# A change to a kernel

A Trainium2 kernel in raw Bass. Each change is traced through the code before it is run; then its result is given, and at the end why.

## The inputs

From the reference program:

~~~python
kernel_name = 'mk_lm_tower_d1_tok_ids256_r4_63e016'
~~~

The reference program's inputs, by name, type and shape:

~~~text
x: int32 [8, 512]
L0_tok_E0: float32 [25000, 75]
L0_tok_E1: float32 [25000, 75]
L0_tok_W0: float32 [75, 64]
L0_tok_b0: float32 [64]
L0_tok_W1: float32 [75, 64]
L0_tok_b1: float32 [64]
L0_tok_Wa: float32 [64, 1]
L0_tok_ba: float32 [1]
L0_attn_Q: float32 [8, 32, 64]
L0_attn_K: float32 [8, 32, 64]
L0_attn_VO: float32 [8, 64, 64]
L0_ffn_W1: float32 [64, 256]
L0_ffn_b1: float32 [256]
L0_ffn_Wg: float32 [256, 8]
L0_ffn_bg: float32 [8]
L0_ffn_Wd: float32 [8, 256, 64]
L0_ffn_bd: float32 [8, 64]
~~~

## The kernel

This version passes the check below. Parts that the changes do not touch are left out, as marked.

~~~python
from contextlib import ExitStack
import numpy as np
import concourse.bass as bass
from concourse import mybir
FP32 = mybir.dt.float32
FP32R = mybir.dt.float32r
INT32 = mybir.dt.int32
ALU = mybir.AluOpType
ACT = mybir.ActivationFunctionType
AX = mybir.AxisListType
B, T, C = 8, 512, 64
EMB = 75
H, R = 8, 32
HID, NE = 256, 8
P = 128
J = T // P
HG = P // R
G = H // HG
M = HID // P
NT = H * J
PAIRS = H // 2
PT = 2 * J
GR = 2 * PAIRS
# ... lines 24 to 40 stand in the diff
OTHERS = {
    "gather": -18, "logits": -12, "alpha": -11, "blend": -11, "moments0": -10, "power0": -10, "normal0": -9, "xa": -9,
    "moments1": 10, "power1": 10, "normal1": 11, "route": 15, "out": 20}
OTHERS.update({f"{name}{h}": h - 6 for name in ("stackq", "stackk") for h in range(H)})
OTHERS.update({f"{name}{p}": 2 * p + at for name, at in (("parts", -2), ("shift", -2), ("ctx", 2), ("acc", 3)) for p in range(PAIRS)})
# ... lines 46 to 54 stand in the diff
MOVED.update({(f"ev{j}", B - 2): 4 - j for j in range(J)})
# ... lines 56 to 69 stand in the diff
def lm_tower(nc, tokens, emb, emb_WB, wa_row, ba_col, weights, vo, vo_last, fb1, Wg, bg_bd, WdT, out):
    ctx = ExitStack()
    with ctx:
# ... lines 73 to 76 left out
        def sem(name):
            return ctx.enter_context(nc.semaphore(name))
        ident = sb("ident", [P, P])
# ... lines 80 to 85 left out
        w_hi = sb("w_hi", [P, WCOLS], FP32R)
        w_lo = sb("w_lo", [P, WCOLS], FP32R)
# ... lines 88 to 103 left out
        alpha = sb("alpha", [P, J, 2])
# ... lines 105 to 112 left out
        xt = [sb(f"xt{n}", [P, T], FP32R) for n in range(2)]
# ... lines 114 to 116 left out
        qst = [sb(f"qst{n}", [3 * R + 2, H, T], FP32R) for n in range(2)]
        kst = [sb(f"kst{n}", [3 * R + 2, H, T], FP32R) for n in range(2)]
        neg_max = sb("neg_max", [P, NT])
        shift_s = [sb(f"shift_s{n}", [P, 2, PT], FP32R) for n in range(2)]
# ... lines 121 to 143 left out
        st_ps = [pb(f"st_ps{n}") for n in range(ST_BANKS)]
        ctx_ps = pb("ctx_ps")
        sh_ps = [pb(f"sh_ps{n}") for n in range(SH_BANKS)]
        def bank(name, b):
            if (name, b) in SPARE:
                return (s_ps + st_ps)[SPARE[name, b]]
            return sh_ps[PLACE[name, b] % SH_BANKS]
        emb_loaded, w_loaded, vo_loaded, late_loaded = sem("emb_loaded"), sem("w_loaded"), sem("vo_loaded"), sem("late_loaded")
        w_split, vox_ready, ident_ready, const_ready = sem("w_split"), sem("vox_ready"), sem("ident_ready"), sem("const_ready")
# ... lines 153 to 160 stand in the diff
        var_ready = [sem(f"var_ready{n}") for n in range(2)]
        rstd_ready = [sem(f"rstd_ready{n}") for n in range(2)]
# ... lines 163 to 168 stand in the diff
        st_done, p_done, pv_done, ctx_read = sem("st_done"), sem("p_done"), sem("pv_done"), sem("ctx_read")
        rden_ready, zsum_ready, acc_done = sem("rden_ready"), sem("zsum_ready"), sem("acc_done")
        gate_in, gate_exp, coef_ready = sem("gate_in"), sem("gate_exp"), sem("coef_ready")
        res_ready, out_stored = sem("res_ready"), [sem(f"out_stored{n}") for n in range(2)]
        mix_step, tail_step, tail_mixed = sem("mix_step"), sem("tail_step"), sem("tail_mixed")
        bias_ready = sem("bias_ready")
        link_sem = {name: sem(f"link_{name}") for name in LINKS}
        STACK = 6 * 16
        block = ctx.enter_context(nc.Block())
        def at_least(eng, sema, value):
            if value > 0:
                eng.wait_ge(sema, value)
        def stack_rows(eng, b, h, dst, src, slot, part):
# ... lines 182 to 187 stand in the diff
        def stack_queries(eng, b, h):
            stack_free(eng, b, h)
            eng.wait_ge(high_ready[f"q{h // HG}"], b + 1)
            stack_rows(eng, b, h, qst, raw_q, 0, 0)
            stack_rows(eng, b, h, qst, raw_q, 2, 0)
            eng.wait_ge(emptied[f"q{h // HG}"], b + 1)
            stack_rows(eng, b, h, qst, raw_q, 1, 1)
        def stack_keys(eng, b, h):
            stack_free(eng, b, h)
            eng.wait_ge(high_ready[f"k{h // HG}"], b + 1)
            stack_rows(eng, b, h, kst, raw_k, 0, 0)
            stack_rows(eng, b, h, kst, raw_k, 1, 0)
            eng.wait_ge(emptied[f"k{h // HG}"], b + 1)
            stack_rows(eng, b, h, kst, raw_k, 2, 1)
        def store_shift(sp, b, p):
            sp.wait_ge(emptied[f"row{p}"], b + 1)
# ... lines 204 to 209 left out
        def store_out(sp, b):
# ... lines 211 to 213 left out
            else:
                sp.wait_ge(res_ready, J * (b + 1))
            sp.dma_start(out[b, :, :].rearrange("(p j) c -> p (j c)", j=J), res[b % 2][:, :, :].rearrange("p j c -> p (j c)")).then_inc(out_stored[b % 2], 16)
        @block.sync
        def _(sp):
            sp.dma_start(idx[:, 0, :], tokens[0, :].rearrange("(p j) -> p j", j=J)).then_inc(idx_loaded, 16)
            sp.dma_start(emb_w[:, :, 0:C], emb_WB).then_inc(emb_loaded, 16)
            sp.dma_start(wa[:, :], wa_row.to_broadcast([EMB + 1, C])).then_inc(emb_loaded, 16)
            sp.dma_start(ba[:, :], ba_col).then_inc(emb_loaded, 16)
            for half_ in range(2):
                sp.dma_start(w_raw[half_ * C:(half_ + 1) * C, :], weights).then_inc(w_loaded, 16)
            sp.dma_start(idx[:, 1:B, :], tokens[1:B, :].rearrange("b (p j) -> p b j", j=J)).then_inc(idx_rest, 16)
            sp.dma_start(vo_raw[:, :, :], vo).then_inc(vo_loaded, 16)
            for half_ in range(2):
                sp.dma_start(vo_base[half_ * C:(half_ + 1) * C, :, :].rearrange("d p c -> d (p c)"), vo_last[half_:half_ + 1, :].to_broadcast([C, PAIRS * C])).then_inc(vo_loaded, 16)
            sp.dma_start(fb1_s[:, :], fb1).then_inc(late_loaded, 16)
            sp.dma_start(wg[:, :, :], Wg.rearrange("(m p) e -> p m e", p=P)).then_inc(late_loaded, 16)
# ... lines 231 to 244 stand in the diff
                        if b > 0:
                            store_shift(sp, b, p)
                for b in due(s, "out"):
                    store_out(sp, b)
            for n in range(2):
                sp.wait_ge(out_stored[n], 16 * (B // 2))
        EMB_ALL, W_ALL, VO_ALL, LATE_ALL = 16 * 3, 16 * 2, 16 * 3, 16 * 4
        GP = nc.gpsimd
        def gather(pool, b):
            pool.wait_ge(idx_loaded if b == 0 else idx_rest, 16)
            at_least(pool, filled["e1_t"], b)
            for j in range(J):
                GP.indirect_dma_start(out=rows[b % 2][:, j, :], out_offset=None, in_=emb,
                                      in_offset=bass.IndirectOffsetOnAxis(ap=idx[:, b, j:j + 1], axis=0)
# ... lines 259 to 265 stand in the diff
            w4 = lw[:, :, :].rearrange("p (j n) c -> p j n c", n=2)
            ops.tensor_tensor(h_all[:, b, :, :], w4[:, :, 0, :], w4[:, :, 1, :], ALU.add).then_inc(h_ready, 1)
        def inverse_std(pool, b, n):
            pool.wait_ge(var_ready[n], b + 1)
            GP.tensor_tensor(rstd[n][:, :], var[n][:, :], half[:, :], ALU.pow).then_inc(rstd_ready[n], 1)
        def copy_x(pool, b):
            pool.wait_ge(link_sem["ln1"], LINKS["ln1"] * b + 3)
            at_least(pool, pv_done, NT // 2 * (b - 1))
            GP.tensor_copy(xa[b % 2][:, :, 0:C - 1], sq[0][:, :, 0:C - 1]).then_inc(xa_ready, 1)
        def accumulate_heads(eng, b, p):
            eng.wait_ge(emptied[f"vo{p}0"], b + 1)
            eng.wait_ge(emptied[f"vo{p}1"], b + 1)
            ops = GP if b < B - 1 or p < PAIRS - 1 else nc.vector
            zp = z[p % 2]
            at_least(eng, acc_done, PAIRS * b + p)
            ops.tensor_tensor(zsum[:, :, :], zp[:, :, 0, :], zp[:, :, 1, :], ALU.add).then_inc(zsum_ready, 1)
# ... lines 282 to 309 left out
        def _(pool):
# ... lines 311 to 319 left out
            for s in range(FIRST, LAST):
# ... lines 321 to 327 left out
                for b in due(s, "xa"):
                    copy_x(pool, b)
                    if b == 0:
                        pool.wait_ge(xa_ready, 1)
                        for n in range(2):
                            GP.memset(kst[n][3 * R:3 * R + 2, :, :].bitcast(FP32), -1.0).then_inc(minus_ready, 1)
                            pool.wait_ge(minus_ready, n + 1)
                for p in range(PAIRS):
                    for b in due(s, f"acc{p}"):
# ... lines 337 to 343 stand in the diff
        AC = nc.scalar
        def exp_probs(act, b, t):
            act.wait_ge(st_done, NT * b + t + 1)
            at_least(act, pv_done, NT // 2 * b + t // 2 - P_BUFS // 2 + 1)
            AC.activation(prob[:, t % P_BUFS, :], st_ps[t % ST_BANKS][:, :], ACT.Exp, scale=-1.0).then_inc(p_done, 1)
        def rows_out(act, b, n):
            act.wait_ge(filled[f"e{n}_t"], b + 1)
            at_least(act, filled[f"p{n}"], b)
            AC.activation(rows_t[0:EMB, n, :], bank(f"e{n}_t", b)[0:EMB, :], ACT.Copy).then_inc(emptied[f"e{n}_t"], 1)
        def proj_out(act, b, n):
            act.wait_ge(filled[f"p{n}"], b + 1)
            at_least(act, mixed, b)
            AC.activation(proj_s[:, :, n, :], bank(f"p{n}", b)[:, 0:J * EW].rearrange("p (j c) -> p j c", c=EW), ACT.Copy).then_inc(emptied[f"p{n}"], 1)
        def alpha_weights(act, b):
            act.wait_ge(alpha_in, b + 1)
            AC.activation(alpha[:, :, :], logit[:, :, :], ACT.Exp).then_inc(alpha_exp, 1)
        def x_out(act, b, n):
            name = ("x_t", "x2_t")[n]
            act.wait_ge(filled[name], b + 1)
            if n == 0:
                at_least(act, filled["k1"], b)
            else:
                at_least(act, filled["hid1"], b)
            AC.activation(xt[n][:, :], bank(name, b)[:, :], ACT.Copy).then_inc(emptied[name], 1)
        def split_high(act, b, g, which):
            name = f"{which}{g}"
# ... lines 370 to 381 stand in the diff
        def ctx_out(act, b, p):
            act.wait_ge(pv_done, NT // 2 * b + J * (p + 1))
            if p >= 2:
                act.wait_ge(filled[f"vo{p - 2}1"], b + 1)
            else:
                at_least(act, filled[f"vo{p + 2}1"], b)
            AC.activation(ctx_s[p % 2][:, :], ctx_ps[:, :], ACT.Copy).then_inc(ctx_read, 1)
        def gelu(act, b, m):
            act.wait_ge(filled[f"hid{m}"], b + 1)
            at_least(act, filled["y3"], b - 1)
            AC.activation(hid[b % 2][:, m, :], bank(f"hid{m}", b)[:, :], ACT.Gelu, bias=fb1_s[:, m:m + 1]).then_inc(emptied[f"hid{m}"], 1)
        def copy_experts(act, b, j):
            act.wait_ge(filled[f"y{j}"], b + 1)
            act.wait_ge(res_ready, mixed_before(b - 1, j + 1))
            AC.activation(yb[:, j, :, :].rearrange("p e c -> p (e c)"), bank(f"y{j}", b)[:, :], ACT.Copy).then_inc(emptied[f"y{j}"], 1)
# ... lines 397 to 400 left out
        def _(act):
            act.preload_act_table_set(EXP_LN)
            act.wait_ge(const_ready, 3)
            for s in range(FIRST, LAST):
# ... lines 405 to 407 left out
                for b in due(s, "x_t"):
# ... lines 409 to 413 left out
                for b in due(s, "x2_t"):
                    if b == B - 1:
                        for j in ON_POOL[B - 2]:
# ... lines 417 to 424 stand in the diff
                if s == GR * B - 1:
                    act.preload_act_table_set(GELU)
                for p in range(PAIRS):
                    for b in due(s, f"ctx{p}"):
# ... lines 429 to 449 stand in the diff
                    for m in range(M):
                        gelu(act, b, m)
                    act.preload_act_table_set(EXP_LN)
                for b in due(s, "gate"):
                    gate_weights(act, b)
        def links(dve, name, b, before=0):
            count = [before]
            def link(ins):
                count[0] += 1
                ins.then_inc(link_sem[name], 1)
# ... lines 460 to 463 left out
        V = nc.vector
        def wide(small, n):
            return small.unsqueeze(2).to_broadcast([P, J, n])
# ... lines 467 to 472 stand in the diff
            dve.wait_ge(emptied["p1"], b + 1)
            logits = proj_s[:, :, :, C]
            link(V.tensor_reduce(lmax[:, :], logits, AX.X, ALU.max))
            after()
            at_least(dve, alpha_exp, b)
            V.tensor_tensor(logit[:, :, :], logits, wide(lmax[:, :], 2), ALU.subtract).then_inc(alpha_in, 1)
        def alpha_norm(dve, b):
            link, after = links(dve, "alpha", b, 1)
# ... lines 481 to 485 left out
            V.tensor_tensor(alpha[:, :, :], alpha[:, :, :], wide(lsum[:, :], 2), ALU.mult).then_inc(alpha_ready, 1)
        def source(b, n):
            return h_all[:, b, :, :] if n == 0 else h1[b % 2][:, :, :]
        def moments(dve, b, n):
# ... lines 490 to 494 left out
            for j in range(J):
                last = V.bn_stats(stats[n][:, j, :], source(b, n)[:, j, :])
            link(last)
            after()
            for j in range(J):
                last = V.bn_aggr(mv[n][:, j, :], stats[n][:, j, :])
# ... lines 501 to 503 left out
        def normalise(dve, b, n):
# ... lines 505 to 508 left out
            for j in range(J):
                last = V.tensor_scalar(sq[n][:, j, :], source(b, n)[:, j, :], mv[n][:, j, 0:1], rstd[n][:, j:j + 1], ALU.subtract, ALU.mult)
            link(last)
            after()
            at_least(dve, filled[("x_t", "x2_t")[n]], b)
            link(V.tensor_copy(xs[n][:, :, 0:C], sq[n][:, :, :]))
        def low_part(dve, b, n):
            links(dve, f"ln{n + 1}", b, 4)[1]()
            V.tensor_tensor(xs[n][:, :, C:2 * C], sq[n][:, :, :], xs[n][:, :, 0:C].bitcast(FP32), ALU.subtract).then_inc(xs_ready[n], 1)
# ... lines 518 to 532 stand in the diff
            V.tensor_copy(shift_s[p % 2][:, 0, :], nm).then_inc(high_shift, 1)
            dve.wait_ge(high_shift, PAIRS * b + p + 1)
            V.tensor_tensor(shift_s[p % 2][:, 1, :], nm, shift_s[p % 2][:, 0, :].bitcast(FP32), ALU.subtract).then_inc(shift_ready, 1)
        def normalise_heads(dve, b, p, u):
            name = f"vo{p}{u}"
            dve.wait_ge(filled[name], b + 1)
            ps = bank(name, b)[:, 0:2 * VOW].rearrange("p (c w) -> p c w", w=VOW)
            own = rden[:, 2 * p + u, :, :]
            V.reciprocal(own, ps[:, :, 2 * C:2 * C + 2]).then_inc(rden_ready, 1)
            dve.wait_ge(rden_ready, 2 * (PAIRS * b + p) + u + 1)
            at_least(dve, acc_done, PAIRS * b + p - 1)
            V.tensor_tensor(z[p % 2][:, 2 * u:2 * u + 2, :, :], ps[:, :, 0:2 * C].rearrange("p c (h e) -> p c h e", e=C),
                            own.unsqueeze(3).to_broadcast([P, 2, 2, C]), ALU.mult).then_inc(emptied[name], 1)
        def gate_logits(dve, b):
            link, after = links(dve, "gate", b)
            dve.wait_ge(filled["gate"], b + 1)
# ... lines 549 to 577 left out
        def bias_rows(dve):
# ... lines 579 to 581 left out
            low = bias[BR:2 * BR, :]
            V.tensor_tensor(low, bg_bd_s[BR:2 * BR, NE:], low.bitcast(FP32), ALU.subtract).then_inc(bias_ready, 1)
        def scale_experts(dve, b, j):
            first = (NE - 1) * ON_DVE.index((b, j))
# ... lines 586 to 589 left out
            for e in range(NE):
                if e > 0:
                    dve.wait_ge(tail_step, first + e)
                ins = V.scalar_tensor_tensor(total, bank(f"y{j}", b)[:, e * C:(e + 1) * C], coef[b % 2][:, j, e:e + 1],
# ... lines 594 to 604 left out
        def _(dve):
# ... lines 606 to 609 left out
            V.tensor_tensor(wa_prod[:, :, :], emb_w[:, :, 0:C], wa[:, :].unsqueeze(1).to_broadcast([EMB + 1, 2, C]), ALU.mult).then_inc(wa_ready, 1)
# ... lines 611 to 615 left out
            V.tensor_copy(w_hi[:, :], w_raw[:, :]).then_inc(w_split, 1)
            dve.wait_ge(w_split, 1)
            V.tensor_tensor(w_lo[:, :], w_raw[:, :], w_hi[:, :].bitcast(FP32), ALU.subtract).then_inc(w_split, 1)
            for s in range(FIRST, LAST):
                if 1 in due(s, "normal0"):
# ... lines 621 to 633 stand in the diff
                for p in range(PAIRS):
                    for u in range(2):
# ... lines 636 to 646 stand in the diff
                for b in due(s, "e1_t"):
                    if b == 0:
                        dve.wait_ge(const_ready, 3)
                        dve.wait_ge(filled["e1_t"], 1)
                        V.tensor_copy(rows_t[0:EMB, 1, :], bank("e1_t", 0)[0:EMB, :]).then_inc(emptied["e1_t"], 1)
                        head_values(dve)
                for b in due(s, "route"):
                    rank_tops(dve, b)
                    route(dve, b)
                    if b == B - 2:
                        bias_rows(dve)
# ... lines 658 to 665 stand in the diff
                        low_part(dve, b, 0)
                for b in due(s, "normal1"):
                    normalise(dve, b, 1)
                    low_part(dve, b, 1)
                for b in due(s, "moments1"):
# ... lines 671 to 685 stand in the diff
                        dve.wait_ge(const_ready, 2)
                    if b == B - 1:
                        scale_experts(dve, B - 2, J - 1)
                    gate_logits(dve, b)
                for j in (0, 2, 3):
                    for b in due(s, f"ev{j}"):
                        if b < B - 2:
                            y_out(dve, b, j)
# ... lines 694 to 699 stand in the diff
                if b == B - 1 and name != "y0":
                    pe.wait_ge(emptied[f"y{int(name[1]) - 1}"], b)
                return
            n = PLACE[name, b]
            assert len(claimed) == n
            claimed.append((name, b))
            if n >= SH_BANKS:
                prev, prev_b = CLAIMS[n - SH_BANKS]
                pe.wait_ge(emptied[prev], prev_b + 1)
# ... lines 709 to 724 stand in the diff
        def context(pe, b, m):
            p, c = divmod(m, J)
            if m == 0:
                pe.wait_ge(xa_ready, b + 1)
            if c == 0:
                at_least(pe, ctx_read, PAIRS * b + p)
            pe.wait_ge(p_done, NT * b + 2 * m + 2)
            for d in range(2):
                last = PE.matmul(ctx_ps[d * C:(d + 1) * C, :], xa[b % 2][:, c, :], prob[:, (2 * m + d) % P_BUFS, :],
                                 start=(c == 0), stop=(c == J - 1))
            last.then_inc(pv_done, 1)
        def transposes(pe, name, b, pieces, rows_):
            claim(pe, name, b)
            for j, piece in enumerate(pieces):
                last = PE.transpose(bank(name, b)[0:rows_, j * P:(j + 1) * P], piece, ident[:, :])
            last.then_inc(filled[name], 1)
        def keep_warm(times):
            for _ in range(times):
                PE.matmul(ctx_ps[:, 0:P], ident[:, :], ident[:, :], start=True, stop=True)
        def embed_t(pe, b, n):
            name = f"e{n}_t"
            claim(pe, name, b)
            for j in range(J):
                if n == 0:
                    pe.wait_ge(rows_loaded[j], 16 * (b + 1))
                last = PE.transpose(bank(name, b)[0:EMB, j * P:(j + 1) * P], rows[b % 2][:, j, n * EMB:(n + 1) * EMB], ident[:, :])
# ... lines 751 to 753 left out
        def embed_proj(pe, b, n):
            name = f"p{n}"
            claim(pe, name, b)
            pe.wait_ge(emptied[f"e{n}_t"], b + 1)
            for j in range(J):
                last = PE.matmul(bank(name, b)[:, j * EW:(j + 1) * EW], rows_t[:, n, j * P:(j + 1) * P], emb_w[:, n, :], start=True, stop=True)
            last.then_inc(filled[name], 1)
        def two_pass(out_ap, o, moving):
            PE.matmul(out_ap, w_hi[:, o:o + P], moving, start=True, stop=False)
            return PE.matmul(out_ap, w_lo[:, o:o + P], moving, start=False, stop=True)
        def project_qk(pe, b, g, which):
            name = f"{which}{g}"
            claim(pe, name, b)
            pe.wait_ge(emptied["x_t"], b + 1)
            two_pass(bank(name, b)[:, :], (QO if which == "q" else KO) + g * P, xt[0][:, :]).then_inc(filled[name], 1)
# ... lines 769 to 774 stand in the diff
            pe.wait_ge(ctx_read, PAIRS * b + p + 1)
            for c in range(2):
                q = (2 * u + c) * P
                last = PE.matmul(bank(name, b)[:, c * VOW:(c + 1) * VOW], ctx_s[p % 2][:, q:q + P], vox[:, p, :], start=True, stop=True)
            last.then_inc(filled[name], 1)
        def hidden(pe, b, m):
            name = f"hid{m}"
            claim(pe, name, b)
            pe.wait_ge(emptied["x2_t"], b + 1)
            two_pass(bank(name, b)[:, :], FO + m * P, xt[1][:, :]).then_inc(filled[name], 1)
        def gate(pe, b):
            claim(pe, "gate", b)
            for m in range(M):
                pe.wait_ge(emptied[f"hid{m}"], b + 1)
            for j in range(J):
                for m in range(M):
                    last = PE.matmul(bank("gate", b)[:, j * NE:(j + 1) * NE], hid[b % 2][:, m, j * P:(j + 1) * P], wg[:, m, :],
                                     start=(m == 0), stop=(m == M - 1))
            last.then_inc(filled["gate"], 1)
        def expert_part(pe, b, j, m):
# ... lines 795 to 800 left out
            last = PE.matmul(bank(name, b)[:, :], hid[b % 2][:, m, j * P:(j + 1) * P], wd[:, m, :], start=(m == 0 and b < B - 2), stop=(m == M - 1))
            if m == M - 1:
                last.then_inc(filled[name], 1)
# ... lines 804 to 806 left out
        def next_layer_in(pe, b, n):
            pe.wait_ge(xs_ready[n], b + 1)
            transposes(pe, ("x_t", "x2_t")[n], b, [xs[n][:, j, :].bitcast(FP32) for j in range(J)], P)
        @block.tensor
        def _(pe):
            pe.wait_ge(ident_ready, 2)
            keep_warm(12)
            for s in range(FIRST, LAST):
# ... lines 815 to 827 stand in the diff
                    for b in due(s, f"vo3{u}"):
                        if b == B - 1 and u == 0:
                            expert_part(pe, B - 2, 0, 0)
                        project_out(pe, b, 3, u)
                for b in due(s, "y1"):
                    experts(pe, b, 1)
# ... lines 834 to 839 stand in the diff
                            pe.wait_ge(vox_ready, 5)
                        project_out(pe, b, 0, u)
                for b in due(s, "x2_t"):
                    next_layer_in(pe, b, 1)
                    if b == B - 1:
                        expert_part(pe, B - 2, 3, 0)
                for u in range(2):
                    for b in due(s, f"vo1{u}"):
# ... lines 848 to 893 stand in the diff
                    for b in due(s, f"hid{m}"):
                        hidden(pe, b, m)
                        if b == B - 1 and m == M - 1:
# ... lines 897 to 901 left out
                for b in due(s, "y0"):
# ... lines 903 to 906 left out
def kernel(x, L0_tok_E0, L0_tok_E1, L0_tok_W0, L0_tok_b0, L0_tok_W1, L0_tok_b1, L0_tok_Wa, L0_tok_ba,
           L0_attn_Q, L0_attn_K, L0_attn_VO, L0_ffn_W1, L0_ffn_b1, L0_ffn_Wg, L0_ffn_bg, L0_ffn_Wd, L0_ffn_bd):
    import concourse.bacc as bacc
# ... lines 910 to 915 stand in the diff
        "emb": a(np.concatenate([np.asarray(L0_tok_E0), np.asarray(L0_tok_E1)], axis=1)),
        "emb_WB": a(np.stack([np.concatenate([np.asarray(w), np.asarray(b).reshape(1, C)]) for w, b in ((L0_tok_W0, L0_tok_b0), (L0_tok_W1, L0_tok_b1))], axis=1)),
        "wa_row": a(np.asarray(L0_tok_Wa).reshape(1, C)),
        "ba_col": a(np.concatenate([np.zeros((EMB, 1), np.float32), np.asarray(L0_tok_ba).reshape(1, 1)])),
        "weights": a(np.concatenate(weights, axis=1)),
        "vo": a(VO.transpose(1, 2, 0, 3).reshape(2 * C, PAIRS, C)),
        "vo_last": a(VO[:, :, C - 1, :].transpose(1, 0, 2).reshape(2, PAIRS * C)),
        "fb1": a(np.asarray(L0_ffn_b1).reshape(M, P).T),
# ... lines 924 to 933 left out
~~~

## The check

Each version is built for the chip and then run in the instruction-level simulator with its race detector on. The run must end, and the outputs must be finite and agree with the reference within bounds. A version can fail by a data race, a semaphore race, a deadlock, NaN or inf, wrong values, a read of memory that it has not written, or a refusal by the build. The simulator fills memory that was never written with NaN and refuses most reads of bytes that still belong to an earlier tile. The race detector takes semaphore waits and drains, with what follows from them, as order. Queue order serves between TensorE's matmuls and transposes, except in the row-tile case below; on another engine it does not order a compute instruction's write after an earlier compute instruction's read, whatever the distance. It also counts as data races, when nothing orders them, two engines on one PSUM bank and 32-partition quadrant, reads included; two matmuls from different row tiles of one tiling mode into one bank and quadrant; and two Pool instructions in which different Q7 cores both read or both write the same 16 partitions, the cores being counted from each operand's start partition. A wait on an engine's compute instruction covers its earlier compute instructions. Most reads of SBUF or PSUM bytes last written under another tensor's name are refused, padding included.

## Change 1, to the kernel above

~~~diff
--- before.py
+++ after.py
@@ -24,17 +24,19 @@
 QUAD = NT // GR
 LEAD = 4
 S_BANKS, ST_BANKS, SH_BANKS = 3, 2, 2
+WARM = 1
 P_BUFS = 2 * QUAD
 VOW = 2 * C + 2
 EW = C + 1
 EPS = 1e-5
 EXP_LN = "natural_log_exp_and_others"
 GELU = "gelu_and_others"
-QO, KO, FO, WCOLS = 0, 256, 512, 768
+QO, KO, FO, DO, WCOLS = 0, 256, 512, 768, 960
 FIRST, LAST = -19, GR * B + 15
+FIRST_KEYS = (1, 2)
 BEFORE = (
     ("x_t", -8), ("vo30", 9), ("vo31", 9), ("y1", 16), ("e0_t", -14), ("e1_t", -14), ("vo00", 3), ("vo01", 3),
-    ("x2_t", 12), ("vo10", 5), ("vo11", 5), ("k1", -2), ("vo20", 7), ("vo21", 7))
+    ("p0", -13), ("p1", -13), ("row1", 0), ("x2_t", 12), ("vo10", 5), ("vo11", 5), ("k1", -2), ("vo20", 7), ("vo21", 7))
 BEHIND = (
     ("row1", 0), ("row2", 2), ("q0", -8), ("k0", -8), ("y2", 17), ("y3", 18), ("p0", -13), ("p1", -13),
     ("row3", 4), ("row0", -2), ("q1", -4), ("hid0", 13), ("hid1", 13), ("gate", 14), ("y0", 15))
@@ -46,9 +48,12 @@
 OTHERS.update({f"mix{j}": 16 + j for j in range(J)})
 OTHERS.update({"ev0": 15, "ev1": 16, "ev2": 17, "ev3": 18})
 WHEN = {**dict(BEFORE + BEHIND), **OTHERS}
-MOVED = {("stackq4", 0): -1, ("stackq5", 0): -2, ("q1", 0): -4, ("k1", 0): -5}
-MOVED.update({(name, 1): 5 for name in ("p0", "p1", "logits")})
-MOVED.update({(name, 1): 4 for name in ("e0_t", "e1_t", "alpha", "blend")})
+MOVED = {("q1", 0): -8, ("k1", 0): -2, ("row1", 0): 1, ("parts1", 0): 1, ("shift1", 0): 1}
+MOVED.update({(f"stackk{h}", 0): 2 - h for h in range(H)})
+MOVED.update({(name, 1): 5 for name in ("p0", "p1")})
+MOVED.update({(name, 1): 4 for name in ("logits",)})
+MOVED.update({(name, 1): 3 for name in ("alpha", "blend")})
+MOVED.update({(name, 1): 2 for name in ("e0_t", "e1_t")})
 MOVED.update({(name, 1): 3 for name in ("moments0", "power0", "normal0", "xa")})
 MOVED.update({(name, 1): 2 for name in ("x_t", "q0", "k0")})
 MOVED.update({("y0", B - 2): 2, ("y1", B - 2): 2, ("y2", B - 2): 1})
@@ -56,14 +61,28 @@
 MOVED.update({(f"mix{j}", B - 2): 3 for j in range(J)})
 MOVED.update({(name, B - 1): -1 for name in ("moments1", "power1", "normal1", "x2_t", "hid0", "hid1", "gate", "route")})
 SPARE = {("y0", B - 2): 0, ("y1", B - 2): 1, ("y2", B - 2): 2, ("y3", B - 2): 3,
-         ("y0", B - 1): 4, ("y1", B - 1): 0, ("y2", B - 1): 1, ("y3", B - 1): 2}
+         ("y0", B - 1): 4, ("y1", B - 1): 0, ("y2", B - 1): 1, ("y3", B - 1): 2,
+         ("q1", 0): 3, ("k1", 0): 4}
 ON_POOL = {B - 2: (0, 1, 2), B - 1: ()}
 ON_DVE = ((B - 2, 3), (B - 1, 0), (B - 1, 1), (B - 1, 2), (B - 1, 3))
 BR = 32
+TWICE = ("p0", "p1", "row1")
+EARLY = (("p0", 1), ("p1", 1), ("row1", 0))
 def due(s, name):
     return [b for b in range(B) if GR * b + WHEN[name] + MOVED.get((name, b), 0) == s]
+def due_in(s, name, table):
+    return [b for b in due(s, name) if ((name, b) in EARLY) == (table is BEFORE) or name not in TWICE]
 def claims(s, table):
-    return [(name, b) for name, _ in table for b in due(s, name)]
+    return [(name, b) for name, _ in table for b in due_in(s, name, table)]
+SLOTS = {(-4, 0): 1, (-4, 1): 2, (-4, 2): 1, (-3, 0): 1, (-3, 1): 1, (-3, 2): 1, (-2, 0): 1, (-1, 0): 1}
+SLOTS.update({(s, q): n for s in range(3) for q, n in enumerate((1, 2, 1, 1, 1))})
+SLOTS.update({(s, q): 1 for s in range(3, GR * B) for q in range(4)})
+FIRST_TILE = {}
+for _slot in sorted(SLOTS):
+    FIRST_TILE[_slot] = sum(SLOTS[x] for x in sorted(SLOTS) if x < _slot)
+def tiles(s, q):
+    first = FIRST_TILE.get((s, q), 0)
+    return [divmod(k, NT) for k in range(first, first + SLOTS.get((s, q), 0)) if k < NT * B]
 CLAIMS = [use for s in range(FIRST, LAST) for table in (BEFORE, BEHIND) for use in claims(s, table) if use not in SPARE]
 PLACE = {use: n for n, use in enumerate(CLAIMS)}
 LINKS = {"alpha": 3, "ln1": 4, "ln2": 4, "gate": 7}
@@ -153,8 +172,8 @@
         ones_ready, minus_ready = sem("ones_ready"), sem("minus_ready")
         idx_loaded, idx_rest = sem("idx_loaded"), sem("idx_rest")
         rows_loaded = [sem(f"rows_loaded{j}") for j in range(J)]
-        filled = {name: sem(f"filled_{name}") for name, _ in BEFORE + BEHIND}
-        emptied = {name: sem(f"emptied_{name}") for name, _ in BEFORE + BEHIND}
+        filled = {name: sem(f"filled_{name}") for name in dict(BEFORE + BEHIND)}
+        emptied = {name: sem(f"emptied_{name}") for name in dict(BEFORE + BEHIND)}
         high_ready = {f"{w}{g}": sem(f"high_ready_{w}{g}") for w in "qk" for g in range(G)}
         wa_ready, alpha_in, alpha_exp, alpha_ready = sem("wa_ready"), sem("alpha_in"), sem("alpha_exp"), sem("alpha_ready")
         mixed, h_ready = sem("mixed"), sem("h_ready")
@@ -163,6 +182,8 @@
         xs_ready = [sem(f"xs_ready{n}") for n in range(2)]
         xa_ready = sem("xa_ready")
         stacked = [sem(f"stacked{h}") for h in range(H)]
+        direct_done, direct_high, direct_low = sem("direct_done"), sem("direct_high"), sem("direct_low")
+        first_turned, first_moved = sem("first_turned"), sem("first_moved")
         s_done, max_done = sem("s_done"), sem("max_done")
         high_shift, shift_ready = sem("high_shift"), sem("shift_ready")
         shift_stored = [sem(f"shift_stored{p}") for p in range(PAIRS)]
@@ -182,6 +203,8 @@
             r = (h % HG) * R
             eng.dma_start(dst[b % 2][slot * R:(slot + 1) * R, h, :].bitcast(FP32),
                           src[h // HG][r:r + R, part, :].bitcast(FP32)).then_inc(stacked[h], 16)
+        def stacks(h, n):
+            return STACK * (n if h > 0 else n - 1)
         def stack_free(eng, b, h):
             at_least(eng, st_done, NT * (b - 2) + PT * (h // 2 + 1))
             at_least(eng, s_done, NT * (b - 1) + J * (h + 1))
@@ -231,14 +254,24 @@
             sp.dma_start(bg_bd_s[:, :], bg_bd.to_broadcast([P, NE + NE * C])).then_inc(late_loaded, 16)
             sp.dma_start(wd[:, :, :], WdT.rearrange("(m p) f -> p m f", p=P)).then_inc(late_loaded, 16)
             for s in range(FIRST, LAST):
-                for p in range(PAIRS):
+                if s == -8:
+                    for h in range(1, 6):
+                        stack_queries(sp, 0, h)
+                        if h not in FIRST_KEYS:
+                            stack_keys(sp, 0, h)
+                for p in range(1, PAIRS):
                     if 0 in due(s, f"shift{p}"):
                         store_shift(sp, 0, p)
+                if s == 1:
+                    for h in range(6, H):
+                        stack_queries(sp, 0, h)
+                        stack_keys(sp, 0, h)
                 for h in range(H):
                     for b in due(s, f"stackq{h}"):
-                        stack_queries(sp, b, h)
+                        if b > 0:
+                            stack_queries(sp, b, h)
                     for b in due(s, f"stackk{h}"):
-                        if b > 0 or h > HG:
+                        if b > 0:
                             stack_keys(sp, b, h)
                 for p in range(PAIRS):
                     for b in due(s, f"shift{p}"):
@@ -259,7 +292,7 @@
                                       ).then_inc(rows_loaded[j], 16)
         def mix_embeddings(eng, b):
             eng.wait_ge(alpha_ready, b + 1)
-            ops = GP if b > 1 else nc.vector
+            ops = GP if b > 0 else nc.vector
             aflat = alpha[:, :, :].rearrange("p j n -> p (j n)").unsqueeze(2).to_broadcast([P, 2 * J, C])
             ops.tensor_tensor(lw[:, :, :], proj_s[:, :, :, 0:C].rearrange("p j n c -> p (j n) c"), aflat, ALU.mult).then_inc(mixed, 1)
             eng.wait_ge(mixed, b + 1)
@@ -337,7 +370,7 @@
                         if b < B - 1 or p < PAIRS - 1:
                             accumulate_heads(pool, b, p)
                 for b in due(s, "blend"):
-                    if b > 1:
+                    if b > 0:
                         mix_embeddings(pool, b)
                 for b in due(s, "gather"):
                     gather(pool, b)
@@ -370,12 +403,23 @@
             raw, scale = (raw_q, -1.0 / C ** 0.5) if which == "q" else (raw_k, 1.0)
             act.wait_ge(filled[name], b + 1)
             for h in range(g * HG, (g + 1) * HG):
-                at_least(act, stacked[h], STACK * b)
+                at_least(act, stacked[h], stacks(h, b))
             AC.activation(raw[g][:, 0, :], bank(name, b)[:, :], ACT.Copy, scale=scale).then_inc(high_ready[name], 1)
+        def direct_high_part(act, which):
+            dst, scale = (qst, -1.0 / C ** 0.5) if which == "q" else (kst, 1.0)
+            n = "qk".index(which)
+            act.wait_ge(direct_done, n + 1)
+            AC.activation(dst[0][0:3 * R, 0, :], st_ps[n][0:3 * R, :], ACT.Copy, scale=scale).then_inc(direct_high, 1)
+        def first_shift_out(act):
+            for d in range(2):
+                act.wait_ge(first_turned, d + 1)
+                src = bank("row0", 0) if d == 0 else ctx_ps
+                ins = AC.activation(qst[0][3 * R:3 * R + 2, d, :], src[0:2, :], ACT.Copy)
+                ins.then_inc(first_moved if d else emptied["row0"], 1)
         def row_out(act, b, p):
-            act.wait_ge(filled[f"row{p}"], b + 1)
+            act.wait_ge(filled[f"row{p}"], b + 1 if p else b)
             if p >= 2:
-                act.wait_ge(shift_stored[p - 2], 32 * (b + 1))
+                at_least(act, shift_stored[p - 2], 32 * (b + 1 if p > 2 else b))
             else:
                 at_least(act, shift_stored[p + 2], 32 * b)
             AC.activation(shift_t[p % 2][:, :], bank(f"row{p}", b)[0:2 * PT, 0:P], ACT.Copy).then_inc(emptied[f"row{p}"], 1)
@@ -417,8 +461,14 @@
                             copy_experts(act, B - 2, j)
                     x_out(act, b, 1)
                 for b in due(s, "k1"):
-                    if b > 0:
-                        split_high(act, b, 1, "k")
+                    split_high(act, b, 1, "k")
+                for n in range(2):
+                    if 1 in due(s, f"p{n}"):
+                        proj_out(act, 1, n)
+                if 1 in due(s, "logits"):
+                    alpha_weights(act, 1)
+                if 0 in due(s, "row1"):
+                    row_out(act, 0, 1)
                 if 0 <= s < GR * B:
                     for t in range(2, QUAD):
                         exp_probs(act, s // GR, s % GR * QUAD + t)
@@ -429,21 +479,29 @@
                         ctx_out(act, b, p)
                 for p in range(PAIRS):
                     for b in due(s, f"row{p}"):
-                        row_out(act, b, p)
+                        if b == 0 and p == 0:
+                            first_shift_out(act)
+                        elif (b, p) != (0, 1):
+                            row_out(act, b, p)
                 for b in due(s, "logits"):
-                    alpha_weights(act, b)
+                    if b != 1:
+                        alpha_weights(act, b)
+                for which in "qk":
+                    for b in due(s, f"{which}0"):
+                        if b == 0:
+                            direct_high_part(act, which)
                 for which in "qk":
                     for b in due(s, f"{which}0"):
                         split_high(act, b, 0, which)
                         if b == 0 and which == "k":
-                            for h in range(HG + 1):
+                            for h in FIRST_KEYS:
                                 stack_keys(act, b, h)
                 for b in due(s, "q1"):
-                    if b > 0:
-                        split_high(act, b, 1, "q")
+                    split_high(act, b, 1, "q")
                 for n in range(2):
                     for b in due(s, f"p{n}"):
-                        proj_out(act, b, n)
+                        if b != 1:
+                            proj_out(act, b, n)
                 for b in due(s, "hid0"):
                     if b == 0:
                         act.wait_ge(late_loaded, LATE_ALL)
@@ -467,6 +525,11 @@
         def row_max(dve, b, n):
             dve.wait_ge(s_done, NT * b + n + 1)
             V.tensor_reduce(neg_max[:, n:n + 1], s_ps[(NT * b + n) % S_BANKS][:, :], AX.X, ALU.min).then_inc(max_done, 1)
+        def maxima(dve, s, q):
+            for b, n in tiles(s, q):
+                row_max(dve, b, n)
+                if n % PT == PT - 1:
+                    shift_parts(dve, b, n // PT)
         def logit_offsets(dve, b):
             link, after = links(dve, "alpha", b)
             dve.wait_ge(emptied["p0"], b + 1)
@@ -518,15 +581,20 @@
         def split_low(dve, b, g, which):
             name = f"{which}{g}"
             raw, scale = (raw_q, -1.0 / C ** 0.5) if which == "q" else (raw_k, 1.0)
-            if b == 0 and g == 1:
-                dve.wait_ge(filled[name], 1)
-                V.tensor_scalar(raw[g][:, 0, :], bank(name, b)[:, :], scale, None, ALU.mult).then_inc(high_ready[name], 1)
             dve.wait_ge(high_ready[name], b + 1)
             V.scalar_tensor_tensor(raw[g][:, 1, :], bank(name, b)[:, :], scale, raw[g][:, 0, :].bitcast(FP32), ALU.mult, ALU.subtract).then_inc(emptied[name], 1)
+        def direct_low_part(dve, which):
+            dst, slot, scale = (qst, 1, -1.0 / C ** 0.5) if which == "q" else (kst, 2, 1.0)
+            n = "qk".index(which)
+            low = dst[0][slot * R:(slot + 1) * R, 0, :]
+            dve.wait_ge(direct_high, n + 1)
+            V.scalar_tensor_tensor(low, st_ps[n][slot * R:(slot + 1) * R, :], scale, low.bitcast(FP32), ALU.mult, ALU.subtract).then_inc(direct_low, 1)
         def shift_parts(dve, b, p):
             dve.wait_ge(max_done, NT * b + PT * (p + 1))
-            if p >= 2:
-                dve.wait_ge(filled[f"row{p - 2}"], b + 1)
+            if p == 2 and b == 0:
+                dve.wait_ge(first_turned, 2)
+            elif p >= 2:
+                dve.wait_ge(filled[f"row{p - 2}"], b + 1 if p > 2 else b)
             else:
                 at_least(dve, filled[f"row{p + 2}"], b)
             nm = neg_max[:, PT * p:PT * (p + 1)]
@@ -621,13 +689,9 @@
                     normalise(dve, 1, 0)
                     low_part(dve, 1, 0)
                 for q in range(2):
-                    b, n = divmod(QUAD * (s + LEAD) - 1 + q, NT)
-                    if 0 <= b < B:
-                        row_max(dve, b, n)
-                    if q == 0:
-                        for p in range(PAIRS):
-                            for b in due(s, f"parts{p}"):
-                                shift_parts(dve, b, p)
+                    maxima(dve, s, q)
+                if 1 in due(s, "logits"):
+                    logit_offsets(dve, 1)
                 for b in due(s, "ev1"):
                     if b < B - 2:
                         y_out(dve, b, 1)
@@ -636,11 +700,13 @@
                         for b in due(s, f"vo{p}{u}"):
                             normalise_heads(dve, b, p, u)
                 for b in due(s, "k1"):
-                    split_low(dve, b, 1, "k")
+                    if b > 0:
+                        split_low(dve, b, 1, "k")
                 for q in range(2, QUAD):
-                    b, n = divmod(QUAD * (s + LEAD) - 1 + q, NT)
-                    if 0 <= b < B:
-                        row_max(dve, b, n)
+                    maxima(dve, s, q)
+                if s == -2:
+                    for which in "qk":
+                        split_low(dve, 0, 1, which)
                 for b in due(s, "acc3"):
                     if b == B - 1:
                         accumulate_heads(dve, b, PAIRS - 1)
@@ -658,8 +724,10 @@
                     if b == B - 1:
                         for j in range(J):
                             scale_experts(dve, b, j)
+                maxima(dve, s, QUAD)
                 for b in due(s, "logits"):
-                    logit_offsets(dve, b)
+                    if b != 1:
+                        logit_offsets(dve, b)
                 for b in due(s, "normal0"):
                     if b != 1:
                         normalise(dve, b, 0)
@@ -671,15 +739,19 @@
                     moments(dve, b, 1)
                 for b in due(s, "alpha"):
                     alpha_norm(dve, b)
-                    if b < 2:
+                    if b < 1:
                         mix_embeddings(dve, b)
                 for b in due(s, "moments0"):
                     moments(dve, b, 0)
                 for which in "qk":
+                    if 0 in due(s, f"{which}0"):
+                        direct_low_part(dve, which)
+                for which in "qk":
                     for b in due(s, f"{which}0"):
                         split_low(dve, b, 0, which)
                 for b in due(s, "q1"):
-                    split_low(dve, b, 1, "q")
+                    if b > 0:
+                        split_low(dve, b, 1, "q")
                 for b in due(s, "gate"):
                     if b == 0:
                         dve.wait_ge(late_loaded, LATE_ALL)
@@ -694,6 +766,9 @@
         PE = nc.tensor
         claimed = []
         def claim(pe, name, b):
+            if (name, b) in SPARE and b == 0:
+                pe.wait_ge(direct_low, "qk".index(name[0]) + 1)
+                return
             if (name, b) in SPARE:
                 pe.wait_ge(max_done, NT * B)
                 pe.wait_ge(p_done, NT * B)
@@ -709,16 +784,21 @@
         def scores(pe, b, n):
             h, c = divmod(n, J)
             k = NT * b + n
-            if c == 0:
-                pe.wait_ge(stacked[h], STACK * (b + 1))
+            if k == 0:
+                pe.wait_ge(direct_low, 2)
+            elif c == 0:
+                pe.wait_ge(stacked[h], stacks(h, b + 1))
             at_least(pe, max_done, k - S_BANKS + 1)
             PE.matmul(s_ps[k % S_BANKS][:, :], qst[b % 2][0:3 * R, h, c * P:(c + 1) * P], kst[b % 2][0:3 * R, h, :],
                       start=True, stop=True).then_inc(s_done, 1)
         def scores_t(pe, b, t):
             p, c, d = t // PT, (t % PT) // 2, t % 2
             h = 2 * p + d
-            if t % PT == 0:
-                pe.wait_ge(shift_stored[p], 32 * (b + 1))
+            if b == 0 and t < 2:
+                pe.wait_ge(first_moved if t else emptied["row0"], 1)
+                pe.wait_ge(emptied["k1" if t else "q1"], 1)
+            elif t % PT == 0:
+                pe.wait_ge(shift_stored[p], 32 * (b + 1 if p else b))
             at_least(pe, p_done, NT * b + t - ST_BANKS + 1)
             PE.matmul(st_ps[t % ST_BANKS][:, :], kst[b % 2][:, h, c * P:(c + 1) * P], qst[b % 2][:, h, :],
                       start=True, stop=True).then_inc(st_done, 1)
@@ -769,6 +849,23 @@
         def shift_row(pe, b, p):
             pe.wait_ge(shift_ready, PAIRS * b + p + 1)
             transposes(pe, f"row{p}", b, [shift_s[p % 2][:, :, :].bitcast(FP32).rearrange("p a t -> p (a t)")], 2 * PT)
+        def direct_projection(pe, which):
+            n = "qk".index(which)
+            for part, (w, last) in enumerate(((w_hi, False), (w_lo, True))):
+                o = DO + n * 3 * R
+                ins = PE.matmul(st_ps[n][0:3 * R, :], w[:, o:o + 3 * R], xt[0][:, :], start=(part == 0), stop=last)
+            ins.then_inc(direct_done, 1)
+        def first_shift(pe):
+            pe.wait_ge(shift_ready, 1)
+            claim(pe, "row0", 0)
+            for d in range(2):
+                dst = bank("row0", 0) if d == 0 else ctx_ps
+                for c in range(J):
+                    last = PE.transpose(dst[0:2, c * P:(c + 1) * P], shift_s[0][:, :, d * J + c].bitcast(FP32), ident[:, :])
+                last.then_inc(first_turned, 1)
+        def score_slot(pe, s, q):
+            for b, n in tiles(s, q):
+                scores(pe, b, n)
         def project_out(pe, b, p, u):
             name = f"vo{p}{u}"
             claim(pe, name, b)
@@ -815,13 +912,13 @@
                 if s == 0:
                     pe.wait_ge(ones_ready, 2)
                     pe.wait_ge(minus_ready, 2)
-                for q in range(2):
-                    b, n = divmod(QUAD * (s + LEAD) - 1 + q, NT)
-                    if 0 <= b < B:
-                        scores(pe, b, n)
-                    if q == 0 and 0 <= s < GR * B:
-                        for t in range(2):
-                            scores_t(pe, s // GR, s % GR * QUAD + t)
+                score_slot(pe, s, 0)
+                if 0 <= s < GR * B:
+                    for t in range(2):
+                        scores_t(pe, s // GR, s % GR * QUAD + t)
+                score_slot(pe, s, 1)
+                if -3 <= s < 0:
+                    keep_warm(WARM)
                 for b in due(s, "x_t"):
                     next_layer_in(pe, b, 0)
                 for u in range(2):
@@ -834,6 +931,11 @@
                 for n in range(2):
                     for b in due(s, f"e{n}_t"):
                         embed_t(pe, b, n)
+                for n in range(2):
+                    if 1 in due(s, f"p{n}"):
+                        embed_proj(pe, 1, n)
+                if 0 in due(s, "row1"):
+                    shift_row(pe, 0, 1)
                 for u in range(2):
                     for b in due(s, f"vo0{u}"):
                         if b == 0 and u == 0:
@@ -848,46 +950,54 @@
                         project_out(pe, b, 1, u)
                 for b in due(s, "k1"):
                     project_qk(pe, b, 1, "k")
-                    if b == 0:
-                        keep_warm(8)
                 for u in range(2):
                     for b in due(s, f"vo2{u}"):
                         project_out(pe, b, 2, u)
                 for q in range(2, QUAD):
-                    b, n = divmod(QUAD * (s + LEAD) - 1 + q, NT)
-                    if 0 <= b < B:
-                        scores(pe, b, n)
+                    score_slot(pe, s, q)
+                    if -4 <= s < 0 and q == 2:
+                        keep_warm(WARM)
                 if 0 <= s < GR * B:
                     for t in range(2, QUAD):
                         scores_t(pe, s // GR, s % GR * QUAD + t)
                 if 1 <= s <= GR * B:
                     for m in range(2):
                         context(pe, (s - 1) // GR, (s - 1) % GR * 2 + m)
+                score_slot(pe, s, QUAD)
                 for b in due(s, "row1"):
-                    shift_row(pe, b, 1)
+                    if b > 0:
+                        shift_row(pe, b, 1)
                 for b in due(s, "row2"):
                     shift_row(pe, b, 2)
                 for which in "qk":
                     for b in due(s, f"{which}0"):
-                        if b == 0:
+                        if b == 0 and which == "q":
                             pe.wait_ge(w_split, 2)
+                            pe.wait_ge(emptied["x_t"], 1)
+                            direct_projection(pe, "q")
+                            direct_projection(pe, "k")
                         project_qk(pe, b, 0, which)
+                        if b == 0 and which == "k":
+                            keep_warm(3)
                 for b in due(s, "y2"):
                     experts(pe, b, 2)
                 for b in due(s, "y3"):
                     if b != B - 2:
                         experts(pe, b, 3)
                 for n in range(2):
-                    for b in due(s, f"p{n}"):
+                    for b in due_in(s, f"p{n}", BEHIND):
                         if b == 0 and n == 0:
                             pe.wait_ge(const_ready, 3)
                             pe.wait_ge(wa_ready, 3)
                         embed_proj(pe, b, n)
                         if b == 0 and n == 1:
-                            keep_warm(20)
+                            keep_warm(28)
                 for p in (3, 0):
                     for b in due(s, f"row{p}"):
-                        shift_row(pe, b, p)
+                        if b == 0 and p == 0:
+                            first_shift(pe)
+                        else:
+                            shift_row(pe, b, p)
                 for b in due(s, "q1"):
                     project_qk(pe, b, 1, "q")
                 for m in range(M):
@@ -910,6 +1020,7 @@
     from concourse.bass_utils import run_bass_kernel_spmd
     a = np.ascontiguousarray
     weights = [np.asarray(L0_attn_Q).reshape(H * R, C).T, np.asarray(L0_attn_K).reshape(H * R, C).T, np.asarray(L0_ffn_W1)]
+    weights += [np.asarray(w)[0].T for w in (L0_attn_Q, L0_attn_K) for _ in range(3)]
     VO = np.asarray(L0_attn_VO).reshape(PAIRS, 2, C, C)
     arrays = {
         "tokens": a(x),
~~~

### Trace

Step 1. The diff in order.
- Constants: `WARM = 1`; `WCOLS` 768 to 960 with `DO = 768`; `FIRST_KEYS`; p0, p1, row1 also listed in `BEFORE`.
- `MOVED`: `("q1", 0): -8`, `("k1", 0): -2`, row1/parts1/shift1 of batch 0 at +1, batch 1 embedding offsets changed.
- `SPARE`: q1 and k1 of batch 0 go to indices 3 and 4, that is st_ps[0] and st_ps[1]. `due_in`, `EARLY`, `SLOTS`, `tiles` are new.
- Semaphores: direct_done, direct_high, direct_low, first_turned, first_moved.
- `stacks(h, n)`: head 0 gets one batch of stacking less. SP issues heads 1 to 5 at s = -8 and heads 6, 7 at s = 1.
- `mix_embeddings` of batch 1 goes to Pool.
- ACT: `direct_high_part`, `first_shift_out`, changed `row_out` counts, split_high of q1/k1 for batch 0.
- DVE: `maxima`, `direct_low_part`, split_low of group 1 at s = -2, shift_parts waits.
- PE: the claim branch for b = 0 spares, score slots, `direct_projection`, `first_shift`, keep_warm places.
- Host: six added 32-column weight blocks.

Step 2. Weight width. The first three arrays give 256 + 256 + 256 = 768 columns. Each `np.asarray(w)[0].T` gives 32, six of them 192, total 960 = `WCOLS`. The q copy starts at 768 and k at 768 + 96 = 864, as `o = DO + n * 3 * R` says. Each widened SBUF buffer grows by 768 B per partition. The shapes agree.

Step 3. Score slots. Slots at s = -4 hold 4 tiles (0 to 3), s = -3 three (4 to 6), s = -2 tile 7, s = -1 tile 8. s = 0, 1, 2 hold six each: 9 to 14, 15 to 20, 21 to 26. s = 3 starts at 27, and the old formula gives QUAD * (3 + 4) - 1 = 27. From there both advance by 4, and the last tile 255 falls at s = 60, q = 0. PE and DVE use one function, so their orders match. Tile 7 at (-2, 0) triggers shift_parts(0, 0), tile 15 at (1, 0) the next, tile 23 at (2, 1), tile 31 at (4, 0). No tile is lost.

Step 4. Claim order, tested for `assert len(claimed) == n`. PE issues early p0/p1/row1 before vo00, while `BEFORE` lists vo00 first. Could both fall in one slot? Early p0, p1 are at -13 + 8 + 5 = 0, early row1 at 0 + 1 = 1; vo00 of batch 0 is at 3. They never meet. The spare claims return before the append and are excluded from `CLAIMS`. The assertion holds there.

Step 5. Head 0 counts. No DMA stacks head 0 for batch 0. `stacks(0, 1)` is 0 and the first score waits `direct_low` 2 instead. For b = 1 the wait is 96, filled by one batch of six DMAs. For h = 1, SP issues three query DMAs and ACT three key DMAs, together 96. The counts fit.

Step 6. row0 counts. `first_shift` never increments filled["row0"], so batch b leaves it at b. `row_out` for p = 0 waits for b, and shift_parts p = 2 waits b for b > 0. emptied["row0"] gets its first count from `first_shift_out` with d = 0, so batch b still leaves b + 1. shift_stored[0] is 32 short and the three readers use 32 * b. These close.

Step 7. Now the slot of q1 for batch 0. `due` tests `GR * b + WHEN[name] + MOVED.get((name, b), 0) == s`, so MOVED is added to WHEN. WHEN["q1"] is -4 from the unchanged line `("q1", -4)` in `BEHIND`, and `OTHERS` has no q1. The slot is 0 - 4 - 8 = -12. The old entry -4 gave -8, the slot of q0 and k0. `FIRST` is -19, so s = -12 is run. No later `MOVED.update` names q1.

Step 8. What does PE need at s = -12? It runs `project_qk(pe, b, 1, "q")`, whose first act is `claim(pe, "q1", 0)`. The pair is in `SPARE` with b == 0, so the line is `pe.wait_ge(direct_low, "qk".index(name[0]) + 1)`, that is direct_low >= 1. Who increments direct_low? Only `direct_low_part` on DVE, after `dve.wait_ge(direct_high, n + 1)`. direct_high comes only from `direct_high_part` on ACT, after `act.wait_ge(direct_done, n + 1)`. direct_done comes only from `direct_projection` on PE, called under `due(s, "q0")` for b = 0. WHEN["q0"] is -8 and batch 0 has no MOVED entry. So the projection is issued four slots after the wait, on the same queue.

Step 9. Could another path release it? The next wait in `project_qk`, emptied["x_t"] >= 1, has the same fault: ACT raises it after filled["x_t"], which PE gives at s = -8 through `next_layer_in`. PE waits for its own later work in both cases. No other printed line increments either semaphore. The static Python loop cannot skip the slot.

Step 10. Do the others stop too? ACT at s = -12 reaches `split_high(act, 0, 1, "q")`, waiting filled["q1"] >= 1, which PE never gives. DVE stops at latest at direct_high or filled["x_t"]. The circle is closed on every schedule.

Step 11. The k1 slot for comparison: -2 - 2 = -4, after q0 and k0 at -8, with its claim on direct_low >= 2. That one would be served, so only q1 is ahead of its producers.

Step 12. Another place: ctx_ps in `first_shift`, issued at s = -2, is read by ACT in `first_shift_out`. PE at s = -1 runs tile 8 (waits stacked[2] and max_done >= 6) and then `keep_warm(WARM)`, which writes ctx_ps[:, 0:P]. Is there a wait on first_moved before it? The only one is in `scores_t` for t = 1, at s = 0. The printed lines order nothing between that write and ACT's read, so this would be a data race. It lies at s = -1, however, behind the block at s = -12.

Step 13. Slots before s = -12 on PE are e0_t/e1_t at -14 and p0/p1 at -13 of batch 0, whose changed part is only `keep_warm(28)`. Its writes to ctx_ps meet no reader that early, so nothing fails before the block.

Step 14. Ranking. The certain fault is the PE wait at s = -12 on direct_low, whose chain starts at PE's own s = -8 instructions. The ctx_ps race comes later and is unreachable. The forecast is a hang or a found deadlock.

Verdict before the run: it deadlocks (chance of passing: 3 in 100).

### Result

The version deadlocked.

~~~text
DeadlockException: Deadlock detected!
simulate(): machine quiescent with 23 timeline(s) still parked — deadlock:
  core 0 I-1081: parked on SemWait { wait: SyncWait { sync_type: semaphore, id: 121, ant_name: Some("filled_e1_t"), wait_mode: sem_ge_imm, wait_value: Some(2), wait_reg: None }, receive_overhead_ns: 8 }
  core 0 I-1772: parked on SemWait { wait: SyncWait { sync_type: semaphore, id: 140, ant_name: Some("filled_q1"), wait_mode: sem_ge_imm, wait_value: Some(1), wait_reg: None }, receive_overhead_ns: 8 }
  core 0 I-3193: parked on SemWait { wait: SyncWait { sync_type: semaphore, id: 200, ant_name: Some("direct_high"), wait_mode: sem_ge_imm, wait_value: Some(1), wait_reg: None }, receive_overhead_ns: 7 }
[cut]
~~~

## Trying a fix

Steps 7 to 10 found it: MOVED puts q1 at s = -12, so `filled_q1` >= 1 (I-1772) and `direct_high` >= 1 (I-3193) never come. The message is cut. Offset -4 puts q1 behind its producers at s = -8. Step 12's ctx_ps race also needs warming stopped before s = -1.

~~~diff
--- before.py
+++ after.py
@@ -49,5 +49,5 @@
 OTHERS.update({"ev0": 15, "ev1": 16, "ev2": 17, "ev3": 18})
 WHEN = {**dict(BEFORE + BEHIND), **OTHERS}
-MOVED = {("q1", 0): -8, ("k1", 0): -2, ("row1", 0): 1, ("parts1", 0): 1, ("shift1", 0): 1}
+MOVED = {("q1", 0): -4, ("k1", 0): -2, ("row1", 0): 1, ("parts1", 0): 1, ("shift1", 0): 1}
 MOVED.update({(f"stackk{h}", 0): 2 - h for h in range(H)})
 MOVED.update({(name, 1): 5 for name in ("p0", "p1")})
@@ -918,5 +918,5 @@
                         scores_t(pe, s // GR, s % GR * QUAD + t)
                 score_slot(pe, s, 1)
-                if -3 <= s < 0:
+                if -3 <= s < -1:
                     keep_warm(WARM)
                 for b in due(s, "x_t"):
@@ -956,5 +956,5 @@
                 for q in range(2, QUAD):
                     score_slot(pe, s, q)
-                    if -4 <= s < 0 and q == 2:
+                    if -4 <= s < -1 and q == 2:
                         keep_warm(WARM)
                 if 0 <= s < GR * B:
~~~

At s = -8 PE issues `direct_projection` and the q0 and k0 projections before q1's claim, so direct_low can arrive. ACT and DVE reach their direct parts without needing q1. With no warming at s = -1, the next PE write to ctx_ps is `context` at s = 1, behind the first_moved wait of `scores_t`. The claim order is unchanged, since q1 is spare. The risk left is a race or count in left-out lines that the deadlock hid. Chance of passing: 82 in 100.

The patched version passed the check.

The pass confirms that with q1 at s = -8 the run ends without a reported race; it was not run on a chip. The offset edit cures the deadlock by putting the claim behind its producers, with no wait added. The two `keep_warm` edits were not tested alone, so no run shows that they were needed. They give up the filler matmuls at s = -1. The printed code shows no further place to mend.

## Why change 1 failed

The rule comes from the code: on one in-order queue, a wait must not precede the instructions that its count depends on. Before the change q1 of batch 0 stood at s = -8, behind the q0 and k0 projections, and `claim` had no direct_low wait. The move alone would have blocked as well, by step 9: `project_qk` also waits for emptied["x_t"], whose chain starts at PE's s = -8. A chip would hang too.

The ctx_ps race rests on a second rule: a write by TensorE into a PSUM bank and 32-partition quadrant needs a wait that covers ScalarE's earlier read of that bank and quadrant. The patched version passed with no filler there; no run had the fillers without the deadlock.

The trace in hindsight. The forecast was right and so was its cause. Steps 7 and 8 decided it.

Step 6 counts "the three readers" of `shift_stored[0]`. The printed ones number two: `row_out` for p = 2 and `scores_t` for p = 0. Any third would stand in left-out lines.

Step 12's race was not reached, since the block comes first. It is likely real, and the trace named only one of two places: the `q == 2` `keep_warm` also ran at s = -1. The patched version has neither, as both conditions now end at `s < -1`. Its pass supports the claim order and counts of steps 3 to 6.

To carry over. When a change moves a use to an earlier slot or gives it a new wait, add the offset to its base slot and check each of its waits, old and new: every link of the producer chain that runs on the same in-order queue must be issued before the wait. Also check filler matmuls that write a bank newly lent to another reader.
